# A change to a kernel

A Trainium2 kernel in Tile for eight cores. Each change is traced through the code before it is run; then its result is given, and at the end why.

## The inputs

From the reference program:

~~~python
kernel_name = 'mk_recurrent_d1_jaxref_r8_89405d'
_drawn_inputs = setup_float32
def setup_float32(seed: int=0):
    np.random.seed(seed)
    _w = jnp.asarray
    def _L0_attn_setup():
        import jax, jax.numpy as jnp
        import numpy as np
        D = 128
        H = 16
        DH = D // H
        key = jax.random.key(0)
        ks = jax.random.split(key, 7)
        s = 0.02
        return {'z': jax.random.normal(ks[0], (8, 128, D), dtype=jnp.float32), 'ln_w': jnp.ones((D,), dtype=jnp.float32), 'ln_b': jnp.zeros((D,), dtype=jnp.float32), 'W_qkv': jax.random.normal(ks[1], (D, 3 * D), dtype=jnp.float32) * s, 'b_qkv': jnp.zeros((3 * D,), dtype=jnp.float32), 'W_proj': jax.random.normal(ks[2], (D, D), dtype=jnp.float32) * s, 'b_proj': jnp.zeros((D,), dtype=jnp.float32)}
    _L0_attn_in = _L0_attn_setup()
    def _L0_ffn_setup():
        import jax, jax.numpy as jnp
        import numpy as np
        from jax import lax
        D = 128
        H = 512
        E = 8
        TOPK = 2
        key = jax.random.key(0)
        ks = jax.random.split(key, 7)
        s = 0.02
        return {'x': jax.random.normal(ks[0], (2, 256, D), dtype=jnp.float32), 'W1': jax.random.normal(ks[1], (E, D, H), dtype=jnp.float32) * s, 'b1': jnp.zeros((E, H), dtype=jnp.float32), 'W2': jax.random.normal(ks[2], (E, H, D), dtype=jnp.float32) * s, 'b2': jnp.zeros((E, D), dtype=jnp.float32), 'Wr': jax.random.normal(ks[3], (D, E), dtype=jnp.float32) * s, 'br': jnp.zeros((E,), dtype=jnp.float32)}
    _L0_ffn_in = _L0_ffn_setup()
    _d = {'L0_attn_z': _L0_attn_in['z'], 'L0_attn_ln_w': _L0_attn_in['ln_w'], 'L0_attn_ln_b': _L0_attn_in['ln_b'], 'L0_attn_W_qkv': _L0_attn_in['W_qkv'], 'L0_attn_b_qkv': _L0_attn_in['b_qkv'], 'L0_attn_W_proj': _L0_attn_in['W_proj'], 'L0_attn_b_proj': _L0_attn_in['b_proj'], 'L0_ffn_W1': _L0_ffn_in['W1'], 'L0_ffn_b1': _L0_ffn_in['b1'], 'L0_ffn_W2': _L0_ffn_in['W2'], 'L0_ffn_b2': _L0_ffn_in['b2'], 'L0_ffn_Wr': _L0_ffn_in['Wr'], 'L0_ffn_br': _L0_ffn_in['br']}
    _x0 = _d['L0_attn_z']
    _d['L0_attn_z'] = jax.random.normal(jax.random.fold_in(jax.random.key(0), 1), (4, 1024, 128), dtype=_x0.dtype)
    del _x0
    return _d
def setup_float32(seed=0):
    import zlib
    import numpy as np
    out = dict(_drawn_inputs(seed))
    spreads = {'L0_attn_ln_w': (1.0, 0.6),
     'L0_attn_ln_b': (0.0, 0.8),
     'L0_attn_b_qkv': (0.0, 0.8),
     'L0_attn_b_proj': (0.0, 0.8),
     'L0_ffn_b1': (0.0, 0.8),
     'L0_ffn_b2': (0.0, 0.1),
     'L0_ffn_br': (0.0, 0.1)}
    factors = {'L0_attn_W_qkv': 8.0, 'L0_attn_W_proj': 8.0, 'L0_ffn_W1': 2.961, 'L0_ffn_W2': 2.671}
    for name, (base, spread) in spreads.items():
        noise = np.random.default_rng([zlib.crc32(name.encode()), seed]).standard_normal(out[name].shape)
        drawn = base * np.exp(spread * noise) if base else spread * noise
        out[name] = jnp.asarray(drawn.astype(out[name].dtype))
    for name, factor in factors.items():
        out[name] = (out[name] * factor).astype(out[name].dtype)
    return out
def setup_inputs():
    return {k: jnp.asarray(v).astype(jnp.bfloat16) for k, v in setup_float32(0).items()}
~~~

## The kernel

This version passes the check below.

~~~python
import math
from contextlib import ExitStack
import concourse.bass as bass
import concourse.tile as tile
from concourse import mybir
from concourse.libnrt import (
    PhysicalAddress,
    get_dma_mask_from_physical,
    logical_to_physical_core_id,
)
FP32 = mybir.dt.float32
BF16 = mybir.dt.bfloat16
I32 = mybir.dt.int32
I16 = mybir.dt.int16
ACT = mybir.ActivationFunctionType
ALU = mybir.AluOpType
AX = mybir.AxisListType
P = 128
D = 128
H = 16
DH = 8
E = 8
HID = 512
EPS = 1e-5
LOG2E = 1.4426950408889634
QSCALE = 128.0 * LOG2E / math.sqrt(DH)
EXP_SCALE = math.log(2.0) / 128.0
EXP_STEPS = (0, 43, 85)
EXP_W = (331 / 1024, 259.5 / 1024, 206 / 1024)
EXP_BIAS = 127 * 128
DEN_LO = 1e-30
DEN_HI = 1e30
def input_shard_spec():
    return {"L0_attn_z": (("core_a", "core_b"), None, None)}
def kernel(tc, ins, outs):
    nc = tc.nc
    out = outs[0]
    z = ins["L0_attn_z"]
    ET = mybir.EngineType
    pid = nc.sync.partition_id()
    half = nc.sync.snap(pid % 2)
    off_own = half * 512
    off_oth = 512 - half * 512
    ctx = ExitStack()
    order_ctx = ExitStack()
    order_ctx.enter_context(tc.manual_schedule(engines={ET.PE, ET.Activation, ET.DVE, ET.Pool}))
    const = ctx.enter_context(tc.tile_pool(name="const", bufs=1))
    work = ctx.enter_context(tc.tile_pool(name="work", bufs=2))
    ptp = ctx.enter_context(tc.tile_pool(name="ptp", bufs=6))
    utp = ctx.enter_context(tc.tile_pool(name="utp", bufs=4))
    ywp = ctx.enter_context(tc.tile_pool(name="ywp", bufs=4))
    htp = ctx.enter_context(tc.tile_pool(name="htp", bufs=10))
    psS = ctx.enter_context(tc.tile_pool(name="psS", bufs=3, space=bass.MemoryType.PSUM))
    psA = ctx.enter_context(tc.tile_pool(name="psA", bufs=2, space=bass.MemoryType.PSUM))
    xall = const.tile([P, 8, D], BF16, name="xall")
    w1raw = const.tile([P, E, HID], BF16, name="w1raw")
    w1last = const.tile([P, E, HID], BF16, name="w1last")
    w1 = const.tile([P, E, HID], BF16, name="w1")
    w2 = const.tile([P, E, 4, D], BF16, name="w2")
    wqkv = const.tile([P, 3 * D], BF16, name="wqkv")
    wp = const.tile([P, D], BF16, name="wp")
    wr = const.tile([P, E], BF16, name="wr")
    b2 = const.tile([E, D], BF16, name="b2")
    lnw = const.tile([P, 1], BF16, name="lnw")
    lnb = const.tile([P, 1], BF16, name="lnb")
    bv = const.tile([P, 1], BF16, name="bv")
    bqk = const.tile([1, 2 * D], BF16, name="bqk")
    bpb = const.tile([P, D], BF16, name="bpb")
    brb = const.tile([P, E], BF16, name="brb")
    W1 = ins["L0_ffn_W1"]
    W2 = ins["L0_ffn_W2"]
    row = lambda ap: ap.rearrange("(o c) -> o c", o=1)
    col = lambda ap: ap.rearrange("(p o) -> p o", o=1)
    nc.sync.dma_start(out=xall[:, 0:4, :], in_=z[0, bass.ds(off_own, 512), :].rearrange("(p n) d -> p n d", n=4))
    nc.sync.dma_start(out=xall[:, 4:8, :], in_=z[0, bass.ds(off_oth, 512), :].rearrange("(p n) d -> p n d", n=4))
    def load_w1(eng, e0, e1):
        eng.dma_start(out=w1raw[:, e0:e1, :], in_=W1[e0:e1].rearrange("e d h -> d e h"))
        eng.dma_start(out=w1last[0:127, e0:e1, :],
                      in_=W1[e0:e1, 127, :].rearrange("(o e) h -> o e h", o=1).broadcast_to([127, e1 - e0, HID]))
    def load_w2(eng, e0, e1):
        eng.dma_start(out=w2[:, e0:e1], in_=W2[e0:e1].rearrange("e (p c) d -> p e c d", c=4))
    nc.scalar.preload_act_table(ACT.Sqrt)
    nc.scalar.dma_start(out=lnw[:], in_=col(ins["L0_attn_ln_w"]))
    nc.scalar.dma_start(out=lnb[:], in_=col(ins["L0_attn_ln_b"]))
    nc.scalar.dma_start(out=bqk[:], in_=row(ins["L0_attn_b_qkv"][0:2 * D]))
    load_w1(nc.sync, 0, 2)
    nc.sync.dma_start(out=w1[127:128], in_=ins["L0_ffn_b1"].rearrange("(o e) h -> o e h", o=1))
    nc.sync.dma_start(out=wqkv[:], in_=ins["L0_attn_W_qkv"][:, :])
    nc.sync.dma_start(out=wr[:], in_=ins["L0_ffn_Wr"][:, :])
    nc.sync.dma_start(out=brb[:], in_=row(ins["L0_ffn_br"]).broadcast_to([P, E]))
    load_w1(nc.sync, 2, 4)
    nc.sync.dma_start(out=b2[:], in_=ins["L0_ffn_b2"][:, :])
    load_w2(nc.sync, 0, 4)
    load_w1(nc.sync, 4, 6)
    load_w1(nc.sync, 6, 8)
    load_w2(nc.sync, 4, 8)
    nc.sync.dma_start(out=wp[:], in_=ins["L0_attn_W_proj"][:, :])
    nc.sync.dma_start(out=bv[:], in_=col(ins["L0_attn_b_qkv"][2 * D:3 * D]))
    nc.sync.dma_start(out=bpb[:], in_=row(ins["L0_attn_b_proj"]).broadcast_to([P, D]))
    def zeros(shape, name, eng=None):
        n = math.prod(shape[1:])
        t = const.tile([shape[0], n // 2], FP32, name=name)
        (eng or nc.gpsimd).memset(t[:], 0.0)
        return t[:].bitcast(BF16)
    warm = const.tile([P, 512], BF16, name="warm")
    nc.vector.memset(warm[:], 0.0)
    vaugs = [nc_v.rearrange("p (c h r) -> p c h r", c=8, h=H)
             for nc_v in [zeros([P, 8 * H * 32], "vaug0", nc.vector)]]
    ident = zeros([P, P], "ident")
    nc.gpsimd.affine_select(out=ident, in_=ident, compare_op=ALU.not_equal, fill=1.0,
                            base=0, pattern=[[-1, P]], channel_multiplier=1)
    xn = const.tile([P, 4, D], BF16, name="xn")
    nc.gpsimd.memset(xn[:, :, 127:128], 1.0)
    mhalf = const.tile([P, 4], FP32, name="mhalf")
    nc.gpsimd.memset(mhalf[:], -0.5)
    wqp = zeros([P, 512], "wqp").rearrange("p (g j r) -> p g j r", g=4, j=4)
    wkp = zeros([P, 512], "wkp").rearrange("p (g j r) -> p g j r", g=4, j=4)
    bqp = zeros([1, 512], "bqp").rearrange("p (g j r) -> p g j r", g=4, j=4)
    bkp = zeros([1, 512], "bkp").rearrange("p (g j r) -> p g j r", g=4, j=4)
    nc.gpsimd.memset(bkp[:, :, :, 8:9], 1.0)
    one = const.tile([1, 1], BF16, name="one")
    nc.gpsimd.memset(one[:], 1.0)
    onesb = const.tile([P, P], BF16, name="onesb")
    nc.gpsimd.memset(onesb[:], 1.0)
    sel = zeros([P, P], "sel")
    for j in range(4):
        nc.gpsimd.memset(sel[32 * j:32 * j + 8, 32 * j + 8:32 * j + 9], -0.5)
    qmask = const.tile([P, 2], FP32, name="qmask")
    nc.gpsimd.memset(qmask[:], 0.0)
    for j in range(4):
        nc.gpsimd.memset(qmask[32 * j:32 * j + 32, j % 2:j % 2 + 1], 1.0)
    sel18 = const.tile([P, 2, 9], BF16, name="sel18")
    idq = ident.rearrange("p (jj ci r) -> p jj ci r", jj=2, ci=2)
    nc.gpsimd.tensor_add(sel18[:], idq[:, :, 0, 0:9], idq[:, :, 1, 0:9])
    vaug = vaugs[0]
    for i in range(len(EXP_W)):
        vaugs.append(const.tile([P, 8, H, 9], BF16, name=f"vaug{i + 1}"))
    nc.gpsimd.memset(vaug[:, :, :, 8:9], 1.0)
    zp = const.tile([P, 8, D], BF16, name="zp")
    xnT = const.tile([P, 512], BF16, name="xnT")
    xT = const.tile([P, 512], BF16, name="xT")
    znT = const.tile([P, 1024], BF16, name="znT")
    lnw32 = const.tile([P, 2], FP32, name="lnw32")
    rst = const.tile([P, 2, 8], FP32, name="rst")
    mv = const.tile([P, 8, 2], FP32, name="mv")
    vv = const.tile([P, 2, 8], FP32, name="vv")
    mean = mv[:, :, 0]
    bn = const.tile([P, 8, 6], FP32, name="bn")
    sq = const.tile([P, 2, 4], FP32, name="sq")
    def stats(n0, n1):
        for n in range(n0, n1):
            nc.vector.bn_stats(out=bn[:, n, :], in_=xall[:, n, :])
    def aggr(n0, n1):
        for n in range(n0, n1):
            nc.vector.bn_aggr(out=mv[:, n, :], in_=bn[:, n, :])
        nc.vector.tensor_scalar(out=vv[:, 0, n0:n1], in0=mv[:, n0:n1, 1], scalar1=EPS, scalar2=None, op0=ALU.add)
        nc.vector.tensor_scalar(out=vv[:, 1, n0:n1], in0=mv[:, n0:n1, 1], scalar1=1.0 + EPS, scalar2=EPS * EPS,
                                op0=ALU.mult, op1=ALU.add)
    def w1_less_last(eng, e0, e1):
        eng.tensor_sub(w1[0:127, e0:e1, :], w1raw[0:127, e0:e1, :], w1last[0:127, e0:e1, :])
    def apply(n):
        nc.vector.tensor_scalar(out=zp[:, n, :], in0=xall[:, n, :], scalar1=mv[:, n, 0:1],
                                scalar2=rst[:, 1, n:n + 1], op0=ALU.subtract, op1=ALU.mult)
    def transpose4(src, n0):
        tp = psA.tile([P, 512], BF16, name="tp", tag="av")
        for n in range(4):
            nc.tensor.transpose(tp[:, n * P:(n + 1) * P], src[:, n0 + n, :], ident)
        return tp
    def warm_up(n):
        ps = psS.tile([P, 512], FP32, name="wps", tag="S")
        for _ in range(n):
            nc.tensor.matmul(ps[:], lhsT=warm[:, 0:P], rhs=warm[:], start=True, stop=True)
    warm_up(8)
    tpx = transpose4(xall, 0)
    warm_up(8)
    stats(0, 4)
    aggr(0, 4)
    nc.scalar.activation(sq[:], vv[:, :, 0:4], ACT.Sqrt)
    nc.scalar.preload_act_table(ACT.Gelu)
    stats(4, 6)
    nc.vector.reciprocal(rst[:, :, 0:4], sq[:])
    for n in range(4):
        nc.vector.tensor_scalar(
            out=xn[:, n, 0:127], in0=xall[:, n, 0:127], scalar1=mv[:, n, 0:1],
            scalar2=rst[:, 0, n:n + 1], op0=ALU.subtract, op1=ALU.mult)
    tp = psA.tile([P, 512], BF16, name="tp", tag="av")
    for n in range(4):
        nc.tensor.transpose(tp[:, n * P:(n + 1) * P], xn[:, n, :], ident)
    warm_up(3)
    w1_less_last(nc.vector, 0, 1)
    stats(6, 8)
    after = nc.vector.tensor_copy(xnT[:], tp[:])
    aggr(4, 8)
    pow_ = nc.gpsimd.tensor_tensor(out=rst[:, 1, 4:8], in0=vv[:, 1, 4:8], in1=mhalf[:], op=ALU.pow)
    bcol = const.tile([P, 8], FP32, name="bcol")
    swr = const.tile([P, E], FP32, name="swr")
    lg = const.tile([P, 4, E], FP32, name="lg")
    wts = const.tile([P, 4, E], FP32, name="wts")
    wtb = const.tile([P, 4, E], BF16, name="wtb")
    wT = const.tile([E, 512], BF16, name="wT")
    yacc = const.tile([P, 4, D], FP32, name="yacc")
    qp = const.tile([P, 4, 2, 512], BF16, name="qp")
    kp = const.tile([P, 4, 1024], BF16, name="kp")
    w1v = w1[:].rearrange("p e (h c) -> p e c h", c=4)
    def zn_half(hf):
        tp = transpose4(zp, hf * 4)
        nc.vector.tensor_scalar(out=znT[:, hf * 512:(hf + 1) * 512], in0=tp[:], scalar1=lnw32[:, 0:1],
                                scalar2=lnw32[:, 1:2], op0=ALU.mult, op1=ALU.add)
    def router():
        rps = psA.tile([P, 5, E], FP32, name="rps", tag="av")
        for n in range(4):
            nc.tensor.matmul(rps[:, n, :], lhsT=xT[:, n * P:(n + 1) * P], rhs=wr[:], start=True, stop=True)
        nc.tensor.matmul(rps[:, 4, :], lhsT=onesb[:], rhs=wr[:], start=True, stop=True)
        nc.vector.tensor_copy(swr[:], rps[:, 4, :])
        per_tok = lambda ap: ap.broadcast_to([P, 4, E])
        per_exp = lambda t: t[:].rearrange("p (o e) -> p o e", o=1).broadcast_to([P, 4, E])
        nc.vector.tensor_mul(lg[:], per_exp(swr), per_tok(mv[:, 0:4, 0:1]))
        nc.vector.tensor_sub(lg[:], rps[:, 0:4, :], lg[:])
        nc.vector.tensor_mul(lg[:], lg[:], per_tok(rst[:, 0, 0:4].rearrange("p (n o) -> p n o", o=1)))
        nc.vector.tensor_add(lg[:], lg[:], per_exp(brb))
        top8 = work.tile([P, 4, 8], FP32, name="top8", tag="top8")
        for n in range(4):
            nc.vector.max(out=top8[:, n, :], in_=lg[:, n, :])
        msk = work.tile([P, 4, E], FP32, name="msk", tag="msk")
        nc.vector.tensor_tensor(out=msk[:], in0=lg[:], in1=top8[:, :, 1:2].broadcast_to([P, 4, E]), op=ALU.is_ge)
        nc.vector.tensor_sub(lg[:], lg[:], top8[:, :, 0:1].broadcast_to([P, 4, E]))
        th = work.tile([P, 4, E], FP32, name="th", tag="th")
        nc.scalar.activation(th[:], lg[:], ACT.Tanh, scale=0.5)
        dn = work.tile([P, 4, E], FP32, name="dn", tag="dn")
        nc.vector.tensor_scalar(out=dn[:], in0=th[:], scalar1=-1.0, scalar2=1.0, op0=ALU.mult, op1=ALU.add)
        nc.vector.reciprocal(dn[:], dn[:])
        nc.vector.scalar_tensor_tensor(out=lg[:], in0=th[:], scalar=1.0, in1=dn[:], op0=ALU.add, op1=ALU.mult)
        nc.vector.tensor_mul(lg[:], lg[:], msk[:])
        rsum = work.tile([P, 4], FP32, name="rsum", tag="rsum")
        nc.vector.tensor_reduce(out=rsum[:], in_=lg[:], axis=AX.X, op=ALU.add)
        nc.vector.reciprocal(rsum[:], rsum[:])
        nc.vector.tensor_mul(wts[:], lg[:], rsum[:].rearrange("p (n o) -> p n o", o=1).broadcast_to([P, 4, E]))
        nc.vector.tensor_copy(wtb[:], wts[:])
    def b2_term():
        tp2 = psA.tile([E, 512], BF16, name="tp2", tag="av")
        for n in range(4):
            nc.tensor.transpose(tp2[:, n * P:(n + 1) * P], wtb[:, n, :], ident)
        nc.vector.tensor_copy(wT[:], tp2[:])
        yps = psA.tile([P, 4, D], FP32, name="yps", tag="av")
        for n in range(4):
            nc.tensor.matmul(yps[:, n, :], lhsT=wT[:, n * P:(n + 1) * P], rhs=b2[:], start=(n == 0), stop=True,
                             skip_group_check=True)
        nc.vector.tensor_copy(yacc[:], yps[:])
    def qk_bias():
        bcol_ps = psA.tile([P, 8], FP32, name="bcol_ps", tag="av")
        for i, (bp_) in enumerate((bqp, bkp)):
            for g in range(4):
                nc.tensor.matmul(bcol_ps[:, i * 4 + g:i * 4 + g + 1], lhsT=bp_[:, g].rearrange("p j r -> p (j r)"),
                                 rhs=one[:], start=True, stop=True)
        nc.vector.tensor_copy(bcol[:], bcol_ps[:])
    class Gelu:
        def __init__(self, e, cp, hts):
            self.e, self.cp, self.hts = e, cp, hts
            self.lag = 5 if e == 0 else 1
        def fill(self):
            self.ps = psS.tile([P, 1024], FP32, name="hp", tag="S")
            for ci in range(2):
                c = self.cp * 2 + ci
                sl = self.ps[:, ci * 512:(ci + 1) * 512]
                nc.tensor.matmul(sl, lhsT=w1v[:, self.e, c, :], rhs=xnT[:], start=True, stop=True)
        def act(self):
            ht = htp.tile([P, 1024], BF16, name="ht", tag="ht")
            nc.scalar.activation(ht[:], self.ps[:], ACT.Gelu)
            self.hts[self.cp] = ht
        def use(self):
            if self.cp == 0:
                return
            e, hts = self.e, self.hts
            yps = psA.tile([P, 4, D], FP32, name="yps", tag="av")
            for n in range(4):
                for c in range(4):
                    nc.tensor.matmul(yps[:, n, :],
                                     lhsT=hts[c // 2][:, (c % 2) * 512 + n * P:(c % 2) * 512 + (n + 1) * P],
                                     rhs=w2[:, e, c, :], start=(n == 0 and c == 0), stop=(c == 3),
                                     skip_group_check=True)
            yw = ywp.tile([P, 4, D], FP32, name="yw", tag="yw")
            nc.vector.tensor_mul(yw[:], yps[:], wts[:, :, e:e + 1].broadcast_to([P, 4, D]))
            nc.gpsimd.tensor_add(yacc[:], yacc[:], yw[:])
    class KJob:
        def __init__(self, g):
            self.g = g
        def fill(self):
            self.ps = psS.tile([P, 1024], FP32, name="kps", tag="S")
            for i in range(2):
                nc.tensor.matmul(self.ps[:, i * 512:(i + 1) * 512], lhsT=wkp[:, self.g].rearrange("p j r -> p (j r)"),
                                 rhs=znT[:, i * 512:(i + 1) * 512], start=True, stop=True)
        def act(self):
            nc.vector.tensor_scalar(out=kp[:, self.g, :], in0=self.ps[:], scalar1=bcol[:, 4 + self.g:5 + self.g],
                                    scalar2=None, op0=ALU.add)
        def use(self):
            pass
    class QJob:
        def __init__(self, g0):
            self.g0 = g0
        def fill(self):
            self.ps = psS.tile([P, 1024], FP32, name="qps", tag="S")
            for i in range(2):
                nc.tensor.matmul(self.ps[:, i * 512:(i + 1) * 512],
                                 lhsT=wqp[:, self.g0 + i].rearrange("p j r -> p (j r)"), rhs=znT[:, 0:512],
                                 start=True, stop=False, skip_group_check=True)
        def act(self):
            self.qs = []
            for i in range(2):
                g = self.g0 + i
                qs = work.tile([P, 512], BF16, name="qs", tag="qs")
                nc.scalar.activation(qs[:], self.ps[:, i * 512:(i + 1) * 512], ACT.Square, bias=bcol[:, g:g + 1])
                self.qs.append(qs)
        def post(self):
            for i in range(2):
                g = self.g0 + i
                sl = self.ps[:, i * 512:(i + 1) * 512]
                nc.tensor.matmul(sl, lhsT=sel, rhs=self.qs[i][:], start=False, stop=True, skip_group_check=True)
                qf = work.tile([P, 512], BF16, name="qf", tag="qf")
                nc.vector.tensor_scalar(out=qf[:], in0=sl, scalar1=bcol[:, g:g + 1], scalar2=QSCALE,
                                        op0=ALU.add, op1=ALU.mult)
                for hp in range(2):
                    nc.gpsimd.tensor_scalar(out=qp[:, g, hp, :], in0=qf[:], scalar1=qmask[:, hp:hp + 1], scalar2=1.0,
                                            op0=ALU.mult, op1=ALU.mult)
        def use(self):
            pass
    class VJob:
        def fill(self):
            self.ps = psS.tile([P, 1024], FP32, name="vps", tag="S")
            for c in range(8):
                nc.tensor.matmul(self.ps[:, c * P:(c + 1) * P], lhsT=znT[:, c * P:(c + 1) * P],
                                 rhs=wqkv[:, 256:384], start=(c % 4 == 0), stop=True, skip_group_check=True)
        def act(self):
            nc.vector.tensor_copy(vaug[:, :, :, 0:8], self.ps[:].rearrange("p (c h r) -> p c h r", c=8, h=H))
            for i, w in enumerate(EXP_W):
                nc.gpsimd.tensor_scalar(out=vaugs[i + 1][:], in0=vaug[:, :, :, 0:9], scalar1=w, scalar2=1.0,
                                        op0=ALU.mult, op1=ALU.mult)
        def use(self):
            pass
    class Att:
        def __init__(self, qt, rden):
            self.qt, self.rden = qt, rden
            self.av = {}
            self.left = {}
            self.ot = const.tile([P, 4, 2, 256], BF16, name="ot", tag="ot")
        def jobs(self, qb, on_dve=()):
            return [ExpJob(self, qb, g, cp, hp, (g * 8 + cp * 2 + hp) in on_dve)
                    for g in range(4) for cp in range(4) for hp in range(2)]
    class ExpJob:
        def __init__(self, att, qb, g, cp, hp, dve):
            self.att, self.qb, self.g, self.cp, self.hp, self.dve = att, qb, g, cp, hp, dve
            self.lag = 3 if dve else 0
        def fill(self):
            self.ps = psS.tile([P, 2, 2, 256], FP32, name="S", tag="S")
            for ci in range(2):
                c = self.cp * 2 + ci
                for jj in range(2):
                    r = 64 * jj
                    nc.tensor.matmul(self.ps[:, jj, ci, :], lhsT=kp[r:r + 64, self.g, c * P:(c + 1) * P],
                                     rhs=self.att.qt[r:r + 64, self.g, self.hp, self.qb * 256:(self.qb + 1) * 256],
                                     start=True, stop=True)
        def act(self):
            if self.dve:
                u = utp.tile([P, 3, 2, 2, 256], I16, name="u", tag="u")
                nc.vector.tensor_scalar(out=u[:, 0], in0=self.ps[:], scalar1=EXP_BIAS, scalar2=0.0, op0=ALU.add,
                                        op1=ALU.max)
                for i in range(1, 3):
                    nc.vector.tensor_scalar(out=u[:, i], in0=u[:, 0], scalar1=float(EXP_STEPS[i]), scalar2=None,
                                            op0=ALU.add)
                self.terms = [(vaugs[i + 1][:], u[:, i].bitcast(BF16)) for i in range(3)]
            else:
                pt = ptp.tile([P, 2, 2, 256], BF16, name="pt", tag="pt")
                nc.scalar.activation(pt[:], self.ps[:], ACT.Exp, scale=EXP_SCALE)
                self.terms = [(vaug, pt)]
        def use(self):
            att, cp, hp, g = self.att, self.cp, self.hp, self.g
            key = (self.qb, g)
            start = key not in att.av
            if start:
                att.av[key] = psA.tile([P, 2, 256], FP32, name="av", tag="av")
                att.left[key] = 8
            av = att.av[key]
            for t, (v, p) in enumerate(self.terms):
                for jj in range(2):
                    h = g * 4 + jj * 2 + hp
                    for ci in range(2):
                        r = 32 * (jj * 2 + ci)
                        nc.tensor.matmul(av[r:r + v.shape[-1], hp, :], lhsT=v[:, cp * 2 + ci, h, :], rhs=p[:, jj, ci, :],
                                         start=(start and t == 0), stop=True, skip_group_check=True)
            att.left[key] -= 1
            if att.left[key] == 0:
                if self.qb == 1 and g == 3:
                    nc.scalar.copy(att.ot[:, g, 0], av[:, 0])
                    nc.vector.tensor_copy(att.ot[:, g, 1], av[:, 1])
                else:
                    nc.vector.tensor_copy(att.ot[:, g], av[:])
    class SumJob:
        def __init__(self, att, qb):
            self.att, self.qb = att, qb
            self.started = False
        def alloc(self):
            self.ps = psS.tile([P, 2, H, 9], FP32, name="os", tag="S")
        def sums(self, gs):
            for n in range(2):
                for g in gs:
                    for hp in range(2):
                        nc.tensor.matmul(self.ps[:, n, g * 4 + hp:g * 4 + hp + 3:2, :],
                                         lhsT=self.att.ot[:, g, hp, n * P:(n + 1) * P],
                                         rhs=sel18[:].rearrange("p h r -> p (h r)"), start=not self.started, stop=True,
                                         skip_group_check=True)
                        self.started = True
        def fill(self):
            self.alloc()
            self.sums(range(4))
        def act(self):
            rd = self.att.rden
            n0 = self.qb * 2
            nc.vector.reciprocal(rd[:, n0:n0 + 2, :], self.ps[:, :, :, 8])
            self.on = work.tile([P, 2, D], BF16, name="on", tag="on")
            for n in range(2):
                nc.vector.tensor_tensor(out=self.on[:, n].rearrange("p (h r) -> p h r", h=H), in0=self.ps[:, n, :, 0:8],
                                        in1=rd[:, n0 + n].rearrange("p (h o) -> p h o", o=1).broadcast_to([P, H, 8]),
                                        op=ALU.mult)
        def use(self):
            pass
        def turn(self):
            self.tp = psA.tile([P, 256], BF16, name="tp", tag="av")
            self.onT = work.tile([P, 256], BF16, name="onT", tag="onT")
            for n in range(2):
                nc.tensor.transpose(self.tp[:, n * P:(n + 1) * P], self.on[:, n, :], ident)
        def project(self, eng):
            for n in range(2):
                sl = slice(n * P, (n + 1) * P)
                (nc.scalar.copy if eng == "act" else nc.vector.tensor_copy)(self.onT[:, sl], self.tp[:, sl])
            self.fps = psA.tile([P, 2, D], FP32, name="fps", tag="av")
            for n in range(2):
                nc.tensor.matmul(self.fps[:, n, :], lhsT=self.onT[:, n * P:(n + 1) * P], rhs=wp[:], start=(n == 0),
                                 stop=True, skip_group_check=True)
        def combine(self):
            tmp = work.tile([P, 2, D], FP32, name="tmp", tag="tmp")
            s = slice(self.qb * 2, self.qb * 2 + 2)
            nc.vector.tensor_mul(tmp[:], self.fps[:], gate[:, s])
            nc.vector.tensor_add(mine[:, s], tmp[:], base[:, s])
    def run(jobs):
        n = len(jobs)
        late = []
        for k in range(min(3, n)):
            jobs[k].fill()
        for k in range(0, n + 6, 2):
            for m in (k, k + 1):
                if m < n:
                    jobs[m].act()
                    late.append((m + getattr(jobs[m], "lag", 0), jobs[m]))
            for m in (k, k + 1):
                if m < n and hasattr(jobs[m], "post"):
                    jobs[m].post()
                if m + 3 < n:
                    jobs[m + 3].fill()
            for m, job in sorted((x for x in late if x[0] <= k), key=lambda x: getattr(x[1], "lag", 0)):
                job.use()
            late = [x for x in late if x[0] > k]
        assert not late
    class Do:
        def __init__(self, *fns, early=False):
            self.fns, self.early = fns, early
        def fill(self):
            pass
        def act(self):
            for f in self.fns if self.early else ():
                f()
        def use(self):
            for f in () if self.early else self.fns:
                f()
    crow = const.tile([P, D], FP32, name="crow")
    gate = const.tile([P, 4, D], FP32, name="gate")
    base = const.tile([P, 4, D], FP32, name="base")
    nm = const.tile([P, 4], FP32, name="nm")
    mine = const.tile([P, 4, D], BF16, name="mine")
    def make_crow():
        cps = psA.tile([P, D], FP32, name="cps", tag="av")
        nc.tensor.matmul(cps[:], lhsT=bv[:].broadcast_to([P, P]), rhs=wp[:], start=True, stop=True)
        nc.vector.tensor_add(crow[:], cps[:], bpb[:])
    def make_gate():
        nc.scalar.activation(gate[:], yacc[:], ACT.Tanh, scale=0.5)
        nc.gpsimd.tensor_scalar(out=gate[:], in0=gate[:], scalar1=0.5, scalar2=0.5, op0=ALU.mult, op1=ALU.add)
        ins = nc.gpsimd.tensor_mul(gate[:], gate[:], yacc[:])
        nc.vector.scalar_tensor_tensor(out=nm[:], in0=mv[:, 0:4, 0], scalar=-1.0, in1=rst[:, 0, 0:4], op0=ALU.mult,
                                       op1=ALU.mult)
        with tc.issue_after(ins.ins):
            for n in range(4):
                nc.gpsimd.tensor_scalar(out=base[:, n, :], in0=xall[:, n, :], scalar1=rst[:, 0, n:n + 1],
                                        scalar2=nm[:, n:n + 1], op0=ALU.mult, op1=ALU.add)
        nc.gpsimd.tensor_add(base[:], base[:], crow[:].rearrange("p (o d) -> p o d", o=1).broadcast_to([P, 4, D]))
        nc.gpsimd.tensor_mul(base[:], base[:], gate[:])
        nc.gpsimd.tensor_add(base[:], base[:], xall[:, 0:4, :])
    rden = const.tile([P, 4, H], FP32, name="rden")
    att = Att(qp, rden)
    gelus = [Gelu(e, cp, hts) for e, hts in enumerate([{} for _ in range(E)]) for cp in range(2)]
    def setup():
        with tc.issue_after(after.ins):
            setup_()
    def setup_():
        nc.vector.tensor_copy(lnw32[:, 0:1], lnw[:])
        nc.vector.tensor_copy(lnw32[:, 1:2], lnb[:])
        nc.gpsimd.tensor_copy(wqp[:, :, :, 0:8], wqkv[:, 0:128].rearrange("p (g j r) -> p g j r", g=4, j=4))
        nc.gpsimd.tensor_copy(wkp[:, :, :, 0:8], wqkv[:, 128:256].rearrange("p (g j r) -> p g j r", g=4, j=4))
        nc.gpsimd.tensor_copy(bqp[:, :, :, 0:8], bqk[:, 0:128].rearrange("p (g j r) -> p g j r", g=4, j=4))
        nc.gpsimd.tensor_copy(bkp[:, :, :, 0:8], bqk[:, 128:256].rearrange("p (g j r) -> p g j r", g=4, j=4))
    def zn0():
        with tc.issue_after(after.ins):
            zn0_()
    def zn1():
        with tc.issue_after(after.ins):
            zn1_()
    def head():
        with tc.issue_after(after.ins), tc.issue_after(pow_.ins):
            head_()
    def zn0_():
        for n in range(4):
            apply(n)
        zn_half(0)
    def zn1_():
        for n in range(4, 8):
            apply(n)
        zn_half(1)
        qk_bias()
    def head_():
        w1_less_last(nc.vector, 1, 2)
        nc.vector.tensor_copy(xT[:], tpx[:])
        router()
        w1_less_last(nc.vector, 2, 3)
        w1_less_last(nc.vector, 3, 4)
        setup()
        for e in range(4, E):
            w1_less_last(nc.gpsimd, e, e + 1)
    order = [gelus[0], Do(head, early=True), gelus[1], Do(zn0, early=True), gelus[2], Do(zn1, early=True), gelus[3], gelus[4],
             VJob(), Do(b2_term, early=True), gelus[5], KJob(0), gelus[6], gelus[7], QJob(0), gelus[8], gelus[9], KJob(1), gelus[10], KJob(2),
             gelus[11], QJob(2), gelus[12], gelus[13], KJob(3), gelus[14], gelus[15], Do(make_crow)]
    on_dve = [k for k in range(32) if k % 10 in (2, 5, 8)]
    e0 = att.jobs(0, on_dve)
    e1 = att.jobs(1, on_dve)
    s0 = SumJob(att, 0)
    s1 = SumJob(att, 1)
    exps = e0[:3] + [Do(make_gate)] + e0[3:]
    exps += e1[:8] + [s0] + e1[8:11] + [Do(s0.turn)] + e1[11:14] + [Do(lambda: s0.project("dve"))]
    exps += e1[14:15] + [Do(s0.combine)] + e1[15:30] + [Do(s1.alloc, lambda: s1.sums(range(3)))] + e1[30:]
    order_ctx.close()
    run(order)
    pe_ctx = ExitStack()
    pe_ctx.enter_context(tc.manual_schedule(engines={ET.PE}))
    run(exps)
    pe_ctx.close()
    s1.sums([3])
    s1.act()
    s1.turn()
    s1.project("act")
    ok = const.tile([P, 4 * H], FP32, name="ok")
    rsmall = rden[:].rearrange("p n h -> p (n h)")
    nbadp = const.tile([P, 1], FP32, name="nbadp")
    nc.vector.tensor_scalar(out=ok[:], in0=rsmall, scalar1=1.0 / DEN_HI, scalar2=None, op0=ALU.is_ge)
    nc.vector.scalar_tensor_tensor(out=ok[:], in0=rsmall, scalar=1.0 / DEN_LO, in1=ok[:], op0=ALU.is_le, op1=ALU.mult)
    nc.vector.tensor_reduce(out=nbadp[:], in_=ok[:], axis=AX.X, op=ALU.min)
    badb = const.tile([P, 1], BF16, name="badb")
    nc.vector.tensor_scalar(out=badb[:], in0=nbadp[:], scalar1=-1.0, scalar2=1.0, op0=ALU.mult, op1=ALU.add)
    bps = psS.tile([1, 1], FP32, name="bps", tag="S")
    nc.tensor.matmul(bps[:], lhsT=badb[:], rhs=onesb[:, 0:1], start=True, stop=True)
    s1.combine()
    badi = const.tile([1, 1], I32, name="badi")
    nc.vector.tensor_copy(badi[:], bps[:])
    nbad = nc.values_load(badi[:], engines=[ET.PE, ET.Activation, ET.DVE], min_val=0, max_val=P)
    with tc.If(nbad != 0):
        smax = const.tile([P, 4, 4, P], BF16, name="smax")
        qm = const.tile([P, 4, 2, 512], BF16, name="qm")
        rden2 = const.tile([P, 4, H], FP32, name="rden2")
        nc.vector.memset(smax[:], 0.0)
        nc.vector.memset(qm[:], 0.0)
        for n in range(4):
            for g in range(4):
                for j in range(4):
                    r = 32 * j
                    sp = psS.tile([P, 1024], FP32, name="sp", tag="S")
                    for i in range(2):
                        nc.tensor.matmul(sp[:, i * 512:(i + 1) * 512], lhsT=qp[r:r + 8, g, j % 2, n * P:(n + 1) * P],
                                         rhs=kp[r:r + 8, g, i * 512:(i + 1) * 512], start=True, stop=True)
                    mx = work.tile([P, 1], FP32, name="mx", tag="mx")
                    nc.vector.tensor_reduce(out=mx[:], in_=sp[:], axis=AX.X, op=ALU.max)
                    nc.vector.tensor_scalar(out=smax[:, n, g, r + 8:r + 9], in0=mx[:], scalar1=-1.0, scalar2=None,
                                            op0=ALU.mult)
        for g in range(4):
            tp = psA.tile([P, 512], BF16, name="tp", tag="av")
            for n in range(4):
                nc.tensor.transpose(tp[:, n * P:(n + 1) * P], smax[:, n, g, :], ident)
            for j in range(4):
                nc.vector.tensor_copy(qm[32 * j:32 * j + 32, g, j % 2], tp[32 * j:32 * j + 32])
                nc.vector.tensor_copy(qm[32 * j:32 * j + 8, g, j % 2], qp[32 * j:32 * j + 8, g, j % 2])
        att2 = Att(qm, rden2)
        for qb in range(2):
            run(att2.jobs(qb))
            s2 = SumJob(att2, qb)
            s2.fill()
            s2.act()
            s2.turn()
            s2.project("dve")
            s2.combine()
    every = [const.tile([P, 7, 2, D], BF16, name=f"every{i}") for i in range(2)]
    with tc.collective(replica_groups=[list(range(8))], shared_outs=[e[:] for e in every], sems=2) as cc:
        for arm in tc.SwitchCoreId([ET.Pool], n=256):
            r = arm.logical % 8
            phys = logical_to_physical_core_id(arm.logical - r, arm.node_id_4, trn_type="TRN2")
            pa = PhysicalAddress.from_phys(phys)
            if r == 0:
                cc.wait_entry_barrier(synchronizes=[e[:] for e in every])
                for i in range(2):
                    cc.wait_inc(cc.sems[i], 7 * 8, acquire=[every[i][:]])
            else:
                mask = get_dma_mask_from_physical(arm.pa.phys, phys)
                m8 = 0
                for b in range(16):
                    if mask >> b & 1 and bin(m8).count("1") < 8:
                        m8 |= 1 << b
                for i in range(2):
                    cc.remote_dma(every[i][:, r - 1], mine[:, 2 * i:2 * i + 2], remote_sem=cc.sems[i], pid=pa.pnc,
                                  routing_id=pa.rid, dma_engine_mask=m8)
    ov = out.rearrange("b s d -> (b s) d").rearrange("(r p n) d -> p r n d", r=8, p=P, n=4)
    with tc.If(nc.sync.snap(pid) == 0):
        nc.sync.dma_start(out=ov[:, 0], in_=mine[:])
        for i in range(2):
            nc.sync.dma_start(out=ov[:, 1:8, 2 * i:2 * i + 2], in_=every[i][:])
    ctx.close()
~~~

## The check

Each version is built for the chip and then run in the instruction-level simulator with its race detector on. The run must end, and the outputs must be finite and agree with the reference within bounds. A version can fail by a data race, a semaphore race, a deadlock, NaN or inf, wrong values, a read of memory that it has not written, or a refusal by the build. The simulator fills memory that was never written with NaN and refuses most reads of bytes that still belong to an earlier tile. Tile gives a tile its slot at its first write; tiles of one tag take their slots in the order in which the code first writes them, while other ready work may be reordered; a deadlock over slots is found when the kernel is built. The race detector takes semaphore waits and drains, with what follows from them, as order. Queue order serves between TensorE's matmuls and transposes, except in the row-tile case below; on another engine it does not order a compute instruction's write after an earlier compute instruction's read, whatever the distance. It also counts as data races, when nothing orders them, two engines on one PSUM bank and 32-partition quadrant, reads included; two matmuls from different row tiles of one tiling mode into one bank and quadrant; and two Pool instructions in which different Q7 cores both read or both write the same 16 partitions, the cores being counted from each operand's start partition. A wait on an engine's compute instruction covers its earlier compute instructions. Most reads of SBUF or PSUM bytes last written under another tensor's name are refused, padding included.

## Change 1, to the kernel above

~~~diff
--- before.py
+++ after.py
@@ -80,14 +80,14 @@
     def load_w2(eng, e0, e1):
         eng.dma_start(out=w2[:, e0:e1], in_=W2[e0:e1].rearrange("e (p c) d -> p e c d", c=4))
     nc.scalar.preload_act_table(ACT.Sqrt)
+    nc.scalar.dma_start(out=wr[:], in_=ins["L0_ffn_Wr"][:, :])
+    nc.scalar.dma_start(out=brb[:], in_=row(ins["L0_ffn_br"]).broadcast_to([P, E]))
     nc.scalar.dma_start(out=lnw[:], in_=col(ins["L0_attn_ln_w"]))
     nc.scalar.dma_start(out=lnb[:], in_=col(ins["L0_attn_ln_b"]))
     nc.scalar.dma_start(out=bqk[:], in_=row(ins["L0_attn_b_qkv"][0:2 * D]))
     load_w1(nc.sync, 0, 2)
     nc.sync.dma_start(out=w1[127:128], in_=ins["L0_ffn_b1"].rearrange("(o e) h -> o e h", o=1))
     nc.sync.dma_start(out=wqkv[:], in_=ins["L0_attn_W_qkv"][:, :])
-    nc.sync.dma_start(out=wr[:], in_=ins["L0_ffn_Wr"][:, :])
-    nc.sync.dma_start(out=brb[:], in_=row(ins["L0_ffn_br"]).broadcast_to([P, E]))
     load_w1(nc.sync, 2, 4)
     nc.sync.dma_start(out=b2[:], in_=ins["L0_ffn_b2"][:, :])
     load_w2(nc.sync, 0, 4)
@@ -186,12 +186,6 @@
     tp = psA.tile([P, 512], BF16, name="tp", tag="av")
     for n in range(4):
         nc.tensor.transpose(tp[:, n * P:(n + 1) * P], xn[:, n, :], ident)
-    warm_up(3)
-    w1_less_last(nc.vector, 0, 1)
-    stats(6, 8)
-    after = nc.vector.tensor_copy(xnT[:], tp[:])
-    aggr(4, 8)
-    pow_ = nc.gpsimd.tensor_tensor(out=rst[:, 1, 4:8], in0=vv[:, 1, 4:8], in1=mhalf[:], op=ALU.pow)
     bcol = const.tile([P, 8], FP32, name="bcol")
     swr = const.tile([P, E], FP32, name="swr")
     lg = const.tile([P, 4, E], FP32, name="lg")
@@ -207,36 +201,48 @@
         nc.vector.tensor_scalar(out=znT[:, hf * 512:(hf + 1) * 512], in0=tp[:], scalar1=lnw32[:, 0:1],
                                 scalar2=lnw32[:, 1:2], op0=ALU.mult, op1=ALU.add)
     def router():
-        rps = psA.tile([P, 5, E], FP32, name="rps", tag="av")
-        for n in range(4):
-            nc.tensor.matmul(rps[:, n, :], lhsT=xT[:, n * P:(n + 1) * P], rhs=wr[:], start=True, stop=True)
-        nc.tensor.matmul(rps[:, 4, :], lhsT=onesb[:], rhs=wr[:], start=True, stop=True)
         nc.vector.tensor_copy(swr[:], rps[:, 4, :])
+        yield
         per_tok = lambda ap: ap.broadcast_to([P, 4, E])
         per_exp = lambda t: t[:].rearrange("p (o e) -> p o e", o=1).broadcast_to([P, 4, E])
         nc.vector.tensor_mul(lg[:], per_exp(swr), per_tok(mv[:, 0:4, 0:1]))
+        yield
         nc.vector.tensor_sub(lg[:], rps[:, 0:4, :], lg[:])
+        yield
         nc.vector.tensor_mul(lg[:], lg[:], per_tok(rst[:, 0, 0:4].rearrange("p (n o) -> p n o", o=1)))
+        yield
         nc.vector.tensor_add(lg[:], lg[:], per_exp(brb))
+        yield
         top8 = work.tile([P, 4, 8], FP32, name="top8", tag="top8")
         for n in range(4):
             nc.vector.max(out=top8[:, n, :], in_=lg[:, n, :])
         msk = work.tile([P, 4, E], FP32, name="msk", tag="msk")
+        ex = work.tile([P, 4, E], FP32, name="ex", tag="ex")
+        yield
+        nc.vector.tensor_sub(ex[:], lg[:], top8[:, :, 0:1].broadcast_to([P, 4, E]))
         nc.vector.tensor_tensor(out=msk[:], in0=lg[:], in1=top8[:, :, 1:2].broadcast_to([P, 4, E]), op=ALU.is_ge)
-        nc.vector.tensor_sub(lg[:], lg[:], top8[:, :, 0:1].broadcast_to([P, 4, E]))
         th = work.tile([P, 4, E], FP32, name="th", tag="th")
-        nc.scalar.activation(th[:], lg[:], ACT.Tanh, scale=0.5)
+        nc.scalar.activation(th[:], ex[:], ACT.Tanh, scale=0.5)
+        yield
+        yield
+        yield
         dn = work.tile([P, 4, E], FP32, name="dn", tag="dn")
         nc.vector.tensor_scalar(out=dn[:], in0=th[:], scalar1=-1.0, scalar2=1.0, op0=ALU.mult, op1=ALU.add)
+        yield
         nc.vector.reciprocal(dn[:], dn[:])
-        nc.vector.scalar_tensor_tensor(out=lg[:], in0=th[:], scalar=1.0, in1=dn[:], op0=ALU.add, op1=ALU.mult)
-        nc.vector.tensor_mul(lg[:], lg[:], msk[:])
+        yield
+        nc.vector.scalar_tensor_tensor(out=ex[:], in0=th[:], scalar=1.0, in1=dn[:], op0=ALU.add, op1=ALU.mult)
+        yield
+        nc.vector.tensor_mul(ex[:], ex[:], msk[:])
+        yield
         rsum = work.tile([P, 4], FP32, name="rsum", tag="rsum")
-        nc.vector.tensor_reduce(out=rsum[:], in_=lg[:], axis=AX.X, op=ALU.add)
+        nc.vector.tensor_reduce(out=rsum[:], in_=ex[:], axis=AX.X, op=ALU.add)
+        yield
         nc.vector.reciprocal(rsum[:], rsum[:])
-        nc.vector.tensor_mul(wts[:], lg[:], rsum[:].rearrange("p (n o) -> p n o", o=1).broadcast_to([P, 4, E]))
+        yield
+        nc.vector.tensor_mul(wts[:], ex[:], rsum[:].rearrange("p (n o) -> p n o", o=1).broadcast_to([P, 4, E]))
+    def b2_term():
         nc.vector.tensor_copy(wtb[:], wts[:])
-    def b2_term():
         tp2 = psA.tile([E, 512], BF16, name="tp2", tag="av")
         for n in range(4):
             nc.tensor.transpose(tp2[:, n * P:(n + 1) * P], wtb[:, n, :], ident)
@@ -245,7 +251,9 @@
         for n in range(4):
             nc.tensor.matmul(yps[:, n, :], lhsT=wT[:, n * P:(n + 1) * P], rhs=b2[:], start=(n == 0), stop=True,
                              skip_group_check=True)
-        nc.vector.tensor_copy(yacc[:], yps[:])
+        yw = ywp.tile([P, 4, D], FP32, name="yw", tag="yw")
+        nc.vector.tensor_copy(yw[:], yps[:])
+        nc.gpsimd.tensor_add(yacc[:], yacc[:], yw[:])
     def qk_bias():
         bcol_ps = psA.tile([P, 8], FP32, name="bcol_ps", tag="av")
         for i, (bp_) in enumerate((bqp, bkp)):
@@ -278,9 +286,12 @@
                                      lhsT=hts[c // 2][:, (c % 2) * 512 + n * P:(c % 2) * 512 + (n + 1) * P],
                                      rhs=w2[:, e, c, :], start=(n == 0 and c == 0), stop=(c == 3),
                                      skip_group_check=True)
-            yw = ywp.tile([P, 4, D], FP32, name="yw", tag="yw")
+            yw = ywp.tile([P, 4, D], FP32, name="yw", tag="yw") if e else yacc
             nc.vector.tensor_mul(yw[:], yps[:], wts[:, :, e:e + 1].broadcast_to([P, 4, D]))
-            nc.gpsimd.tensor_add(yacc[:], yacc[:], yw[:])
+            if e:
+                nc.gpsimd.tensor_add(yacc[:], yacc[:], yw[:])
+            if e == 1:
+                b2_term()
     class KJob:
         def __init__(self, g):
             self.g = g
@@ -440,10 +451,10 @@
             s = slice(self.qb * 2, self.qb * 2 + 2)
             nc.vector.tensor_mul(tmp[:], self.fps[:], gate[:, s])
             nc.vector.tensor_add(mine[:, s], tmp[:], base[:, s])
-    def run(jobs):
+    def run(jobs, filled=0):
         n = len(jobs)
         late = []
-        for k in range(min(3, n)):
+        for k in range(filled, min(3, n)):
             jobs[k].fill()
         for k in range(0, n + 6, 2):
             for m in (k, k + 1):
@@ -496,45 +507,44 @@
     att = Att(qp, rden)
     gelus = [Gelu(e, cp, hts) for e, hts in enumerate([{} for _ in range(E)]) for cp in range(2)]
     def setup():
-        with tc.issue_after(after.ins):
-            setup_()
-    def setup_():
-        nc.vector.tensor_copy(lnw32[:, 0:1], lnw[:])
-        nc.vector.tensor_copy(lnw32[:, 1:2], lnb[:])
         nc.gpsimd.tensor_copy(wqp[:, :, :, 0:8], wqkv[:, 0:128].rearrange("p (g j r) -> p g j r", g=4, j=4))
         nc.gpsimd.tensor_copy(wkp[:, :, :, 0:8], wqkv[:, 128:256].rearrange("p (g j r) -> p g j r", g=4, j=4))
         nc.gpsimd.tensor_copy(bqp[:, :, :, 0:8], bqk[:, 0:128].rearrange("p (g j r) -> p g j r", g=4, j=4))
         nc.gpsimd.tensor_copy(bkp[:, :, :, 0:8], bqk[:, 128:256].rearrange("p (g j r) -> p g j r", g=4, j=4))
-    def zn0():
-        with tc.issue_after(after.ins):
-            zn0_()
-    def zn1():
-        with tc.issue_after(after.ins):
-            zn1_()
-    def head():
-        with tc.issue_after(after.ins), tc.issue_after(pow_.ins):
-            head_()
-    def zn0_():
-        for n in range(4):
-            apply(n)
-        zn_half(0)
-    def zn1_():
-        for n in range(4, 8):
-            apply(n)
-        zn_half(1)
-        qk_bias()
-    def head_():
-        w1_less_last(nc.vector, 1, 2)
-        nc.vector.tensor_copy(xT[:], tpx[:])
-        router()
-        w1_less_last(nc.vector, 2, 3)
-        w1_less_last(nc.vector, 3, 4)
-        setup()
         for e in range(4, E):
             w1_less_last(nc.gpsimd, e, e + 1)
-    order = [gelus[0], Do(head, early=True), gelus[1], Do(zn0, early=True), gelus[2], Do(zn1, early=True), gelus[3], gelus[4],
-             VJob(), Do(b2_term, early=True), gelus[5], KJob(0), gelus[6], gelus[7], QJob(0), gelus[8], gelus[9], KJob(1), gelus[10], KJob(2),
-             gelus[11], QJob(2), gelus[12], gelus[13], KJob(3), gelus[14], gelus[15], Do(make_crow)]
+    nc.scalar.copy(xT[:], tpx[:])
+    rps = psA.tile([P, 5, E], FP32, name="rps", tag="av")
+    for n in range(4):
+        nc.tensor.matmul(rps[:, n, :], lhsT=xT[:, n * P:(n + 1) * P], rhs=wr[:], start=True, stop=True)
+    nc.tensor.matmul(rps[:, 4, :], lhsT=onesb[:], rhs=wr[:], start=True, stop=True)
+    w1_less_last(nc.vector, 0, 1)
+    stats(6, 8)
+    after = nc.vector.tensor_copy(xnT[:], tp[:])
+    aggr(4, 8)
+    w1_less_last(nc.vector, 1, 2)
+    pow_ = nc.gpsimd.tensor_tensor(out=rst[:, 1, 4:8], in0=vv[:, 1, 4:8], in1=mhalf[:], op=ALU.pow)
+    setup()
+    fill_ins = [lambda: w1_less_last(nc.vector, 2, 3)]
+    fill_ins += [lambda n=n: apply(n) for n in range(4)]
+    fill_ins += [lambda: nc.vector.tensor_copy(lnw32[:, 0:1], lnw[:]), lambda: nc.vector.tensor_copy(lnw32[:, 1:2], lnb[:])]
+    fill_ins += [lambda n=n: apply(n) for n in range(4, 7)]
+    fill_ins += [lambda: zn_half(0), lambda: apply(7), qk_bias, lambda: w1_less_last(nc.vector, 3, 4), lambda: zn_half(1)]
+    order_ctx.close()
+    gelus[0].fill()
+    gelus[1].fill()
+    gelus[2].fill()
+    order_ctx.enter_context(tc.manual_schedule(engines={ET.DVE}))
+    for _ in router():
+        if fill_ins:
+            fill_ins.pop(0)()
+    for f in fill_ins:
+        f()
+    order_ctx.close()
+    order = [gelus[0], gelus[1], gelus[2], gelus[3], gelus[4],
+             VJob(), gelus[5], KJob(0),
+             gelus[6], gelus[7], QJob(0), gelus[8], gelus[9], KJob(1), gelus[10], KJob(2), gelus[11], QJob(2),
+             gelus[12], gelus[13], KJob(3), gelus[14], gelus[15], Do(make_crow)]
     on_dve = [k for k in range(32) if k % 10 in (2, 5, 8)]
     e0 = att.jobs(0, on_dve)
     e1 = att.jobs(1, on_dve)
@@ -543,8 +553,7 @@
     exps = e0[:3] + [Do(make_gate)] + e0[3:]
     exps += e1[:8] + [s0] + e1[8:11] + [Do(s0.turn)] + e1[11:14] + [Do(lambda: s0.project("dve"))]
     exps += e1[14:15] + [Do(s0.combine)] + e1[15:30] + [Do(s1.alloc, lambda: s1.sums(range(3)))] + e1[30:]
-    order_ctx.close()
-    run(order)
+    run(order, filled=3)
     pe_ctx = ExitStack()
     pe_ctx.enter_context(tc.manual_schedule(engines={ET.PE}))
     run(exps)
~~~

### Trace

**Step 1. The hunks.**
- DMA hunk: the loads of `wr` and `brb` move from the `nc.sync` queue to the head of the `nc.scalar` queue.
- Hunk at 186: `warm_up(3)`, `w1_less_last(.., 0, 1)`, `stats(6, 8)`, the `xnT` copy, `aggr(4, 8)` and the pow leave this place (the `warm_up(3)` for good).
- `router()`: becomes a generator. The `rps` matmuls move out, a new `work` tile `ex` takes over from `lg` after the maximum, and `wtb` is cast in `b2_term`.
- `b2_term`: ends in a `yw` copy and a Pool add into `yacc`, where a plain copy into `yacc` stood.
- `Gelu.use`: for e = 0 the product goes straight into `yacc`; for e = 1 `b2_term()` follows.
- `run`: gains `filled`.
- The setup block: helpers are inlined, `fill_ins` is woven into `router()`, `gelus[0..2].fill()` come early, and `order` loses its `Do(head)`, `Do(zn0)`, `Do(zn1)` and `Do(b2_term)` entries.
- Last hunk: `run(order, filled=3)`.

**Step 2. DMA moves.** `wr` is first read by the `rps` matmuls and `brb` by `tensor_add(lg[:], lg[:], per_exp(brb))`. Both reads are traced after both loads, and the semaphores come from the dependency tracking, whichever queue issues. No bytes change. Closed.

**Step 3. The woven head: does every `fill_ins` entry run, and in a usable order?** The yields of `router()` are: swr, mul, sub, mul, add, max, three around Tanh, dn, reciprocal, stt, mask, reduce, reciprocal. That is 15. `fill_ins` has 1 + 4 + 2 + 3 + 5 = 15 entries, so each is popped once. `apply(0..3)` and both `lnw32` copies precede `zn_half(0)`; `apply(7)` precedes `zn_half(1)`. `apply(4..7)` reads `rst[:, 1, 4:8]`, which `pow_` writes earlier in the trace. `qk_bias` reads `bqp` and `bkp`, filled by `setup()` before. The operands are all there.

**Step 4. PSUM tag "av", two slots.** First writes run: `tpx`, `tp` (xn), `rps`, `tp` (zn half 0), `bcol_ps`, `tp` (zn half 1), then the `yps` tiles. Could the fixed DVE order wait on itself? `rps` needs `tpx` released, which the ACT copy `nc.scalar.copy(xT[:], tpx[:])` does. The zn half 0 tile needs the xn `tp` released by the `xnT` copy, placed earlier on DVE. `bcol_ps` needs `rps` released, whose last read is `tensor_sub(lg[:], rps[:, 0:4, :], lg[:])`, the third router operation, while the DVE read of `bcol_ps` is the thirteenth filler. zn half 1 needs one of the two preceding tiles, both read earlier on DVE. No cycle.

**Step 5. Tag "S", three slots.** The two warm-up tiles have no reader and are released after their matmuls. Then `gelus[0..2]` fill three slots. They read `xnT` and `w1` for experts 0, 0 and 1, both subtracted before. `run` starts its prefill at `range(3, 3)`, which is empty, and `order[0:3]` are exactly those three jobs, so none is filled twice or missed. At k = 0 jobs 0 and 1 act before jobs 3 and 4 are filled. Slots advance.

**Step 6. `ex` in place of `lg`.** `ex` is written by `tensor_sub` before Tanh reads it; `msk` compares `lg`, which is no longer modified, with the second maximum, giving the same mask as before. The softmax weights are unchanged in value: `th`, `dn`, then `ex`. `wtb` is written in `b2_term` from the finished `wts`. This holds.

**Step 7. Who writes `yacc` first?** In the former code `nc.vector.tensor_copy(yacc[:], yps[:])` in `b2_term` did, through `Do(b2_term, early=True)` at index 9, thus in the act phase of k = 8. The Gelu uses for e = 0 (index 2, lag 5, due 7) and e = 1 (index 6, lag 1, due 7) both came in the use phase of k = 8, after it.

Now `b2_term` only adds. The sole plain write is `nc.vector.tensor_mul(yw[:], yps[:], ...)` with `yw` being `yacc`, for e = 0. No memset of `yacc` stands in the code: `yacc = const.tile([P, 4, D], FP32, name="yacc")` only declares it. So the e = 0 use must be traced ahead of e = 1.

**Step 8. The run loop by hand.** `self.lag = 5 if e == 0 else 1` is not touched by the diff. Indices in the new `order`: `gelus[0]` 0, `gelus[1]` 1, `gelus[2]` 2, `gelus[3]` 3, `gelus[4]` 4, `VJob` 5, `gelus[5]` 6.
- k = 0: jobs 0 and 1 act; due values 0 + 5 = 5 and 1 + 5 = 6. Nothing has due ≤ 0.
- k = 2: jobs 2 and 3 act; due values 3 and 4. Nothing has due ≤ 2.
- k = 4: jobs 4 and 5 act; due values 5 and 5 (VJob has lag 0). Due ≤ 4: jobs 2 and 3. `gelus[2].use()` returns at `cp == 0`. `gelus[3].use()` has e = 1 and cp = 1, so it goes on.
- k = 6: due ≤ 6: jobs 0, 1, 4, 5. Here `gelus[1].use()`, e = 0, is traced.

So e = 1 comes a whole trip before e = 0. At k = 4 the code issues `yw = ywp.tile(...)`, the multiply, and `nc.gpsimd.tensor_add(yacc[:], yacc[:], yw[:])`. Its in0 is `yacc`, to which nothing has yet been written. Then `b2_term()` adds into it as well.

**Step 9. Could scheduling put the e = 0 write first?** The dependencies follow the trace: the e = 0 `tensor_mul` into `yacc` is traced after the Pool reads and writes of `yacc`, so it is held behind them. No schedule reverses it. The read of unwritten bytes is therefore certain.

**Step 10. What follows if the read were tolerated.** The e = 0 write at k = 6 overwrites all of `yacc`, discarding the e = 1 product and the `b2` term. Experts 2 to 7 then add on top. The NaN fill would be wiped away and the gate would be finite but lacking two terms. That is a second, later fault of the same cause.

**Step 11. Remaining places.** `b2_term` called inside `use` takes two "av" tiles after `yps` of e = 1, whose reader, the multiply, is already traced; the slots free. The `yw` pool has four slots, each read by a Pool add. GpSimd touches only SBUF here, in keeping with the Trainium skill's PSUM page, which denies it PSUM. Later `run(exps)` is unchanged.

**Step 12. Weighing.** The build shows no slot cycle and no illegal operand. The first fault is expected at the Pool add of expert 1, which reads `yacc` before any write; it is certain on every schedule. Being reported as a NaN, or as wrong values through step 10, are the lesser alternatives. The forecast is a read of memory never written.

Verdict before the run: it reads memory that it has not written, or goes out of bounds (chance of passing: 3 in 100).

### Result

The version read memory that it had not written, or went out of bounds.

~~~text
concourse.bass_interp.WorkerFailure: Worker process crashed during simulation: 1 (exit code 1), 2 (exit code 1), 3 (exit code 1), 4 (exit code 1), 5 (exit code 1), 6 (exit code 1), 7 (exit code 1), 8 (exit code 1)
Worker 1 raised RuntimeError: Attempt to read data for sbuf tensor yacc_268 (id: 54) accessed memory that's uninitialized
(The other workers' errors are in this exception's `raised`, and on stderr.)
~~~

## Trying a fix

Steps 7 to 9 found it: yacc_268 (id 54) is `yacc`, read uninitialized by expert 1's Pool add at k = 4, while expert 0's plain write waits until k = 6. The retained lag of 5 must become 1; 2 or 3 ties at k = 4 and sorts later.

~~~diff
--- before.py
+++ after.py
@@ -265,5 +265,5 @@
         def __init__(self, e, cp, hts):
             self.e, self.cp, self.hts = e, cp, hts
-            self.lag = 5 if e == 0 else 1
+            self.lag = 1
         def fill(self):
             self.ps = psS.tile([P, 1024], FP32, name="hp", tag="S")
~~~

With lag 1, `gelus[1]` falls due at 2 and writes all of `yacc` at k = 2; expert 1 and `b2_term` add at k = 4. Both expert 0 `ht` tiles exist after k = 0, and `wts` is already traced. The earlier `yps` takes an "av" slot whose readers precede it on DVE, so a slot cycle is unlikely. The remaining risk is a race or ordering fault in the moved head that the uninitialized read hid. Chance of passing: 88 in 100.

The patched version passed the check.

The pass confirms that tracing expert 0's write first closes the uninitialized read, and that no race, slot deadlock or wrong value lay behind it; the patched version was not run on a chip. The patch cures the fault without adding order beyond the need. It gives up the long lag of expert 0's use. The try's "must become 1" is too strict: with lag 0 `gelus[1]` falls due at 1, which is also used at k = 2. A memset of `yacc` with an add for e = 0 would be another place, at the price of the direct write. No run tested the other hunks alone.

## Why change 1 failed

Rule: most reads need their bytes written by an earlier traced write, and the dependencies follow the trace. Before the change `nc.vector.tensor_copy(yacc[:], yps[:])`, from `Do(b2_term, early=True)`, came in the act phase of k = 8, ahead of every add. The lag of 5 mattered there: it held expert 0's add, at index 2, to the use phase of k = 8, where lag 1 would have put it at k = 4, before the copy. The change makes expert 0's product the first write and moves `gelus[1]` to index 1, but keeps the lag of 5, so expert 1's add is traced first.

On a chip the fault would do harm (not run): by the code, expert 0's later write would discard expert 1's product and the `b2` term, leaving wrong values.

The trace in hindsight. The forecast was right. Steps 7 and 8 decided it: the sole plain write of `yacc`, and the due values that trace it a trip too late.

The recount agrees with Step 3: 15 yields against 1 + 4 + 2 + 3 + 5 = 15 fillers, with `qk_bias` thirteenth. Both former uses due at 7 do fall in k = 8.

The result settles that a read of `yacc`, and no build refusal, comes first. The second fault of Step 10 is absent from the patched version, where expert 0 writes at k = 2 and expert 1 adds at k = 4. The pass of that version also bears out Steps 3 to 6, since its head, slot order before `run(order, filled=3)` and `ex` are the same.

To carry over. When a change moves an accumulator's initialising write into a job of a lagged software pipeline, recompute each job's index plus lag and confirm that the initialising write is traced before every accumulating one: in an earlier trip, or earlier within the same trip by phase and by the sort on lag.
